# A change to a kernel

A Trainium2 kernel in raw Bass. Each change is traced through the code before it is run; then its result is given, and at the end why.

## The inputs

From the reference program:

~~~python
kernel_name = 'mk_perceiver_d4_seqx_r4_76f787'
~~~

The reference program's inputs, by name, type and shape:

~~~text
x: float32 [1, 128, 256]
ctx_1024: float32 [1, 12544, 256]
mask_BxS2_bf1: bool [1, 12544]
L0_xattn_Wq: float32 [256, 256]
L0_xattn_bq: float32 [256]
L0_xattn_Wk: float32 [256, 256]
L0_xattn_bk: float32 [256]
L0_xattn_Wv: float32 [256, 256]
L0_xattn_bv: float32 [256]
L0_xattn_Wo: float32 [256, 256]
L0_xattn_bo: float32 [256]
L0_attn_W_q: float32 [256, 256]
L0_attn_W_dkv: float32 [256, 64]
L0_attn_W_uk: float32 [64, 256]
L0_attn_W_uv: float32 [64, 256]
L0_attn_W_o: float32 [256, 256]
L0_attn_ln_gamma: float32 [64]
L0_attn_ln_beta: float32 [64]
L0_ffn_w_gate: float32 [768, 256]
L0_ffn_w_up: float32 [768, 256]
L0_ffn_w_down: float32 [256, 768]
L1_xattn_Wq: float32 [256, 256]
L1_xattn_bq: float32 [256]
L1_xattn_Wk: float32 [256, 256]
L1_xattn_bk: float32 [256]
L1_xattn_Wv: float32 [256, 256]
L1_xattn_bv: float32 [256]
L1_xattn_Wo: float32 [256, 256]
L1_xattn_bo: float32 [256]
L1_attn_w_qkv: float32 [256, 3072]
L1_attn_w_out: float32 [1024, 256]
L1_attn_b_out: float32 [256]
L1_attn_ln_gamma: float32 [256]
L1_attn_ln_beta: float32 [256]
L1_ffn_W1: float32 [8, 256, 1024]
L1_ffn_b1: float32 [8, 1024]
L1_ffn_W2: float32 [8, 1024, 256]
L1_ffn_b2: float32 [8, 256]
L1_ffn_Wr: float32 [256, 8]
L1_ffn_br: float32 [8]
L2_xattn_projection: float32 [64, 256]
L2_attn_Wqkv: float32 [16, 256, 48]
L2_attn_bqkv: float32 [16, 48]
L2_attn_Wout: float32 [256, 256]
L2_attn_bout: float32 [256]
L2_ffn_weight: float32 [256, 256]
L2_ffn_bias: float32 [256]
L3_xattn_Wq: float32 [256, 256]
L3_xattn_bq: float32 [256]
L3_xattn_Wk: float32 [256, 256]
L3_xattn_bk: float32 [256]
L3_xattn_Wv: float32 [256, 256]
L3_xattn_bv: float32 [256]
L3_xattn_Wo: float32 [256, 256]
L3_xattn_bo: float32 [256]
L3_xattn_theta: float32 [16]
L3_xattn_gate: float32 [256]
L3_attn_Wq: float32 [256, 256]
L3_attn_bq: float32 [256]
L3_attn_Wk: float32 [256, 256]
L3_attn_bk: float32 [256]
L3_attn_Wv: float32 [256, 256]
L3_attn_bv: float32 [256]
L3_attn_Wo: float32 [256, 256]
L3_attn_bo: float32 [256]
L3_ffn_Wg: float32 [4, 256]
L3_ffn_bg: float32 [4]
L3_ffn_Wi: float32 [1024, 256]
L3_ffn_Wo: float32 [256, 1024]
L3_ffn_A: float32 [4, 4, 256]
L3_ffn_B: float32 [4, 1024, 4]
~~~

## The kernel

This version passes the check below. Parts that the changes do not touch are left out, as marked.

~~~python
from contextlib import ExitStack
import numpy as np
import concourse.bass as bass
from concourse import mybir
ALU = mybir.AluOpType
ACT = mybir.ActivationFunctionType
F32 = mybir.dt.float32
F32R = mybir.dt.float32r
BF16 = mybir.dt.bfloat16
U8 = mybir.dt.uint8
U32 = mybir.dt.uint32
AX_X = mybir.AxisListType.X
ABSMAX = bass.bass_isa.ReduceOp.absmax
P = 128
S = 128
D = 256
DC = D // P
T = 12544
H = 16
DH = D // H
# ... lines 21 to 63 left out
def constants():
    p = np.arange(P)
    half = DH // 2
# ... lines 67 to 70 left out
    fill = np.where(p == 0, high, np.where(p == 1, 1e8 - high, 0.0))[:, None] * np.ones((1, P))
# ... lines 72 to 84 left out
    def after(self, ins):
        self.n += 1
        ins.then_inc(self.sem, 1)
        self.eng.wait_ge(self.sem, self.n)
class Layer:
    def __init__(self, net, name):
        self.net, self.nc, self.name = net, net.nc, name
        self.sems = {}
        self.ctx = ExitStack()
# ... lines 94 to 97 left out
    def sb(self, name, shape, dt=F32):
        return self.ctx.enter_context(self.nc.sbuf_tensor(f"{self.name}_{name}", shape, dt))
# ... lines 100 to 102 left out
        self.ps = self.ctx.enter_context(self.nc.psum_tensor(f"{self.name}_ps", [P, 8, BANK], F32))
# ... lines 104 to 109 left out
class Net:
    def __init__(self, nc, ctx, ins):
        self.nc, self.ins = nc, ins
        self.const_at, n = columns(CONSTS)
        self.const_sb = ctx.enter_context(nc.sbuf_tensor("consts", [P, n], F32))
        self.ident_bf = ctx.enter_context(nc.sbuf_tensor("ident_bf", [P, P], BF16))
# ... lines 116 to 122 stand in the diff
        self.first_loaded = nc.alloc_semaphore("x_and_consts_loaded")
    def const(self, name):
        a, b = self.const_at[name]
        return self.const_sb[:, a:b]
    def w(self, layer, name, **split):
        at = weights_at(layer)
        a, b = columns(PACKS[layer])[0][name]
        v = self.arena[:, at + a:at + b]
        return v.rearrange("p (c n) -> p c n", **split) if split else v
# ... lines 132 to 141 left out
class NormRows:
    def __init__(self, L, bank=7):
        self.L, self.net, self.bank = L, L.net, bank
# ... lines 145 to 148 left out
        self.xnT = L.sb("xnT", [P, DC, S])
    def vector(self, dve):
        L, x = self.L, self.net.x
# ... lines 152 to 158 left out
        L = self.L
# ... lines 160 to 165 left out
        L = self.L
# ... lines 167 to 171 left out
    def scalar(self, act):
        L = self.L
        act.wait_ge(L["xnT_in_psum"], 1)
        act.activation(self.xnT[:, :, :], L.ps[:, self.bank, 0:DC * P].rearrange("p (c n) -> p c n", c=DC),
                       ACT.Copy).then_inc(L["xnT_ready"], 1)
class Transposed:
    def __init__(self, L, tag, src, C, dst, bank):
        self.L, self.tag, self.src, self.C, self.dst, self.bank = L, tag, src, C, dst, bank
    def tensor(self, pe, ready, n=1):
        L, C = self.L, self.C
# ... lines 182 to 187 left out
        L, C = self.L, self.C
# ... lines 189 to 199 left out
        last = pe.matmul(out, xT[:, c, :], W[:, c, cols], start=start and c == 0, stop=stop and c == C - 1)
    return last
def project_T(pe, out, xT, W, cols):
    C = W.shape[1]
    for c in range(C):
        last = pe.matmul(out, W[:, c, cols], xT[:, c, :], start=c == 0, stop=c == C - 1, skip_group_check=True)
    return last
def wide(ap, n):
    return ap.unsqueeze(2).broadcast_to([ap.shape[0], ap.shape[1], n])
def times(ap, m):
    return ap.unsqueeze(1).broadcast_to([ap.shape[0], m, ap.shape[1]])
class SelfAttention:
# ... lines 212 to 214 left out
        self.L, self.dh, self.scale, self.causal, self.units = L, dh, scale, causal, units
# ... lines 216 to 225 left out
    def spread_vector(self, dve, u, qT):
        L, per = self.L, P // self.dh
# ... lines 228 to 233 left out
        last.then_inc(L["q_heads_ready"], 1)
    def scores(self, pe, u):
        L, per, bank = self.L, P // self.dh, u % 2 * 2
        pe.wait_ge(L["q_heads_ready"], u + 1)
        if u >= 2:
            pe.wait_ge(L[self.BANK_FREED], u - 1)
        for g in range(2):
            if self.causal:
                pe.matmul(L.ps[:, bank + g, :], L.net.ident_bf[:, :],
                          L.net.causal_bf[:, :, :].rearrange("p a b -> p (a b)"), start=True, stop=False,
                          skip_group_check=True)
# ... lines 245 to 250 left out
        L, dh = self.L, self.dh
# ... lines 252 to 259 left out
        L = self.L
# ... lines 261 to 276 left out
    def scalar(self, act):
        L = self.L
        for u in range(self.units + 1):
# ... lines 280 to 283 left out
            if u:
# ... lines 285 to 288 left out
                act.activation(self.pT[:, v % 2, 0:4, :], L.ps[:, b, :].rearrange("p (h n) -> p h n", h=4),
                               ACT.Copy).then_inc(L["pT_ready_act"], 1)
    def divide(self, dve, u):
        L, dh, width = self.L, self.dh, self.HEADS * self.dh
        dve.wait_ge(L["out_in_psum"], u + 1)
        dve.tensor_tensor(self.out[:, u * width:(u + 1) * width].rearrange("p (h n) -> p h n", n=dh),
                          L.ps[:, u % 2 * 2, 0:width].rearrange("p (h n) -> p h n", n=dh),
                          wide(self.den[:, u % 2, 1, :], dh), ALU.mult).then_inc(L["attended"], 1)
    def vector(self, dve, qT):
        L, o = self.L, self.L.order(dve, "attention_dve")
        for u in range(self.units + 1):
            if u < self.units:
# ... lines 301 to 304 left out
                dve.tensor_tensor(self.p[:, u % 2, :, :], self.scores_psum(u), wide(self.mx[:, u % 2, :], S),
                                  ALU.subtract).then_inc(L["centred"], 1)
# ... lines 307 to 320 left out
class TransposedSelfAttention(SelfAttention):
    BANK_FREED = "centred"
    def output(self, pe, u):
        L, dh = self.L, self.dh
# ... lines 325 to 331 left out
        L = self.L
# ... lines 333 to 345 left out
    def scalar(self, act):
        L = self.L
        for u in range(self.units + 1):
# ... lines 349 to 352 left out
            if u:
# ... lines 354 to 357 left out
                act.activation(self.pT[:, v % 2, :, :], L.ps[:, b:b + 2, :].rearrange("p b (h n) -> p (b h) n", h=4),
                               ACT.Copy).then_inc(L["pT_ready"], 1)
# ... lines 360 to 363 left out
    def vector(self, dve, qT):
        L, o = self.L, self.L.order(dve, "attention_dve")
        for u in range(self.units + 1):
            if u < self.units:
# ... lines 368 to 371 left out
                dve.tensor_tensor(self.p[:, u % 2, :, :], self.scores_psum(u), wide(self.mx[:, u % 2, :], S),
                                  ALU.subtract).then_inc(L["centred"], 1)
                if u + 2 < self.units:
                    self.spread_vector(dve, u + 2, qT)
            if u:
# ... lines 377 to 381 left out
                dve.tensor_tensor(p, p, wide(den[:, 1, :], S), ALU.mult).then_inc(L["p_divided"], 1)
KEYS = 2 * P
NCHUNK = T // KEYS
# ... lines 385 to 388 left out
    return ring.count(ring[j]) * i + ring[:j].count(ring[j])
def turns(eng, count, body):
# ... lines 391 to 410 stand in the diff
            if u == 6 and b:
                at["factor", b] = len(at)
            if 0 <= m < NCHUNK:
                at["scores", m, u] = len(at)
    return at
E_AT = e_order()
class CrossAttention:
    PIECES = 9
    PIECE_OPS = 7
    def __init__(self, L, causal=False, masked=False, turned=False, dequantizing=False):
        self.L, self.net, self.nc, self.dequantizing = L, L.net, L.nc, dequantizing
        self.causal, self.masked, self.turned = causal, masked, turned
        self.norm = NormRows(L, bank=ACC_BANK)
        sb = L.sb
        self.w_halves = [sb(f"w_halves{h}", [P, 2, DC, D], F32R) for h in range(2)]
        self.q_hi = sb("q_hi", [P, H, S], F32R)
        self.q_packed = [sb(f"q_packed{c}", [P, H, S], F32R) for c in range(2)]
# ... lines 428 to 430 left out
        self.k_ring = sb("k_ring", [P, K_RING, 2, DC, KEYS], F32R)
        self.v_ring = sb("v_ring", [P, V_RING, 2, H, DH + 1])
        self.k_packed = [sb(f"k_packed{c}", [P, 4, DC, KEYS], F32R) for c in range(2)]
# ... lines 434 to 442 stand in the diff
        self.qT = flat[:, 0:DC * S].rearrange("p (c n) -> p c n", n=S)
        self.qT_halves = flat[:, DC * S:3 * DC * S].rearrange("p (a c n) -> p a c n", a=2, n=S)
        self.qT_swapped = flat[:, 3 * DC * S:4 * DC * S].rearrange("p (c n) -> p c n", n=S)
# ... lines 446 to 449 left out
        self.rden = sb("rden", [S, H])
# ... lines 451 to 461 left out
        if turned:
            self.turn = sb("turn", [P, 24])
    def w(self, name, **split):
# ... lines 465 to 472 stand in the diff
            sp.wait_ge(L["ctx_split"], n - 2)
        sp.dma_start(self.ctx_chunk[n % 3][:, :, :].rearrange("p c t -> p (c t)"), self.net.ins["ctx_chunks"][n])\
          .then_inc(L[f"ctx_loaded{n % 3}"], 16)
    def pack_keys(self, sp, m, quarter):
# ... lines 477 to 482 stand in the diff
        sp.dma_start(self.k_packed[s][0:32, quarter, :, :].rearrange("p d t -> p (d t)").bitcast(F32),
                     self.k_ring[own, m % K_RING, 0, :, :].rearrange("p d t -> p (d t)").bitcast(F32))\
          .then_inc(L[f"packed{s}_{quarter}"], 16)
        sp.dma_start(self.k_packed[s][32:96, quarter, :, :].rearrange("p d t -> p (d t)").bitcast(F32),
                     self.k_ring[own, m % K_RING, :, :, :].rearrange("p a d t -> p a (d t)").bitcast(F32))\
          .then_inc(L[f"packed{s}_{quarter}"], 16)
    def load_key_mask(self, act, m):
        L, s = self.L, m % 2
        row = self.mask_dram[1:2, m * KEYS:(m + 1) * KEYS].unsqueeze(1).broadcast_to([2, H // 2, KEYS])
        act.dma_start(self.k_packed[s][98:100, :, :, :].rearrange("p q d t -> p (q d) t").bitcast(F32), row)\
           .then_inc(L[f"key_mask_loaded{s}"], 16)
    def load_mask(self, act, n):
        L, s = self.L, n % 2
        if n >= 2:
            act.wait_ge(L["fill_ready"], n - 1)
# ... lines 498 to 521 stand in the diff
        for name in ahead:
            if 0 <= i < parts(name):
                self.net.load_weights_part(sp, name, i)
            i -= parts(name)
    def sync(self, sp):
# ... lines 527 to 532 stand in the diff
            for k in range(2):
                sp.dma_start(self.mask_dram[k].rearrange("(t n) -> t n", t=NT), self.mask_rows[:, k, :])\
                  .then_inc(L["mask_stored"], 16)
            for r in range(4):
                sp.dma_start(self.fill_terms[32 * r:32 * r + 2, :].bitcast(F32), self.net.const("fill")[0:2, :])\
# ... lines 538 to 556 stand in the diff
        for c in range(DC):
            last = project_T(pe, L.ps[:, 0, c * S:(c + 1) * S], xnT, self.w("Wq", c=DC), slice(c * P, (c + 1) * P))
        if self.turned:
            for c in range(DC):
                last = project_T(pe, L.ps[:, 1, c * S:(c + 1) * S], xnT, self.w("Wq_swapped", c=DC),
                                 slice(c * P, (c + 1) * P))
        last.then_inc(L["q_in_psum"], 1)
    def pe_project(self, pe, n, part):
        if n >= NCHUNK:
            return
        L, x, (wk, wv) = self.L, self.ctx_halves[n % 3], self.w_halves
# ... lines 568 to 577 stand in the diff
                d = part
                last = pe.matmul(L.ps[:, KV_BANK, d * KEYS:(d + 1) * KEYS], wk[:, b, e, d * P:(d + 1) * P],
# ... lines 580 to 586 stand in the diff
    def pe_batch(self, pe, step, half):
        g = step // 2 - 1
        if not 0 <= g < GROUPS:
            return
        L, d, k = self.L, step % 2, half
        batch = 4 * g + 2 * d + k
        n, s = self.keys_of(g), 2 * g % K_RING
        chunks = n // KEYS
        if d == 0 and k == 0:
            pe.wait_ge(L["k_hi_ready"], 2 * g + chunks)
            if self.masked:
                pe.wait_ge(L["fill_ready"], 2 * g + chunks)
        if batch:
            pe.wait_ge(L["batch_reduced"], 2 * batch)
        if self.masked:
            for r in range(4):
                own = slice(32 * r, 32 * r + 2)
                pe.matmul(L.ps[:, M_BANK + r, 0:n], self.fill_terms[own, :], self.fill_rows[g % 2][own, 0:n],
                          start=True, stop=False, tile_position=(32 * r, 0), skip_group_check=True)
        cornered = self.causal and g == GROUPS - 1
        for r in range(4):
            own = slice(32 * r, 32 * r + 32)
            last = pe.matmul(L.ps[:, M_BANK + r, 0:n], self.q_hi[own, 8 * d + 2 * r + k, :],
                             self.k_ring[own, s:s + chunks, 0, d, :], start=not self.masked, stop=not cornered,
                             tile_position=(32 * r, 0), skip_group_check=True)
        if cornered:
            for r in range(4):
                last = pe.matmul(L.ps[:, M_BANK + r, n - P:n], self.net.ident_bf[:, :], self.net.causal_bf[:, 0, :],
                                 start=False, stop=True, skip_group_check=True)
        last.then_inc(L["batch_scored"], 1)
    def pe_unit(self, pe, m, u):
        if not 0 <= m < NCHUNK:
            return
        L, s, half, quarter = self.L, m % 2, u // 4, u % 4
        unit = E_AT["scores", m, u]
        bank = E_BANKS[unit % 2]
        q = self.q_packed[m // BLOCK % 2]
        if u == 0 and m % BLOCK == 0:
            pe.wait_ge(L["shift_loaded"], 16 * (m // BLOCK + 1))
        if half == 0:
            pe.wait_ge(L[f"packed{s}_{quarter}"], 32 * (m // 2 + 1))
        if u == 0 and self.masked:
# ... lines 629 to 634 stand in the diff
                      self.net.causal_T_bf[:, :, :].rearrange("p a b -> p (a b)"), start=True, stop=False,
                      skip_group_check=True)
        for d in range(DC):
            pair = quarter + 4 * d
            last = pe.matmul(L.ps[:, bank, d * 2 * S:(d + 1) * 2 * S],
                             self.k_packed[s][:, quarter, d, half * P:(half + 1) * P],
                             q[:, 2 * pair:2 * pair + 2, :].rearrange("p h n -> p (h n)"), start=not cornered,
                             stop=True, skip_group_check=True)
        last.then_inc(L["e_filled"], 1)
    def pe_turned(self, pe, b):
        L, unit = self.L, E_AT["turned", b]
        pe.wait_ge(L["stage_ready"], b + 1)
        if unit >= 2:
            pe.wait_ge(L["e_drained"], unit - 1)
        pe.transpose(L.ps[0:64, E_BANKS[unit % 2], 0:S], self.stage[:, :], self.net.const("identity"))\
          .then_inc(L["e_filled"], 1)
    def pe_factor(self, pe, b):
        L, unit = self.L, E_AT["factor", b]
# ... lines 653 to 660 stand in the diff
            return
        L, t = self.L, 2 * m + half
        pe.wait_ge(L["e_drained"], E_AT["scores", m, 4 * half + 3] + 1)
        if half == 0 and m and m % BLOCK == 0:
            pe.wait_ge(L["rescaled"], m // BLOCK)
        for h in range(H):
            q, col = h % 4 * 32, h // 4 * S
            at = h % 8 // 2 * 4 + h // 8 * 2 + h % 2
            last = pe.matmul(L.ps[q:q + DH + 1, ACC_BANK, col:col + S], self.v_ring[:, m % V_RING, half, h, :],
                             self.p[t % P_RING][:, at, :], start=False, stop=True, skip_group_check=True)
        last.then_inc(L["tile_attended"], 1)
    def tensor(self, pe):
        L = self.L
# ... lines 674 to 676 left out
        pe.matmul(L.ps[:, ACC_BANK, :], self.net.zeros_bf[:, 0:P], self.net.zeros_bf[:, :], start=True, stop=True,
                  skip_group_check=True)
# ... lines 679 to 685 stand in the diff
                    pe.wait_ge(L["fill_terms_loaded"], 64)
# ... lines 687 to 712 stand in the diff
        last.then_inc(L["sums_in_psum"], 1)
        self.attended.tensor(pe, L["o_ready"])
        self.attended.wait(pe)
        project(pe, L.ps[:, 2, 0:D], self.oT, self.w("Wo", c=DC), slice(0, D)).then_inc(L["y_in_psum"], 1)
    def act_unit(self, act, m, u):
        if not 0 <= m < NCHUNK:
            return
        L, t, quarter = self.L, 2 * m + u // 4, u % 4
        unit = E_AT["scores", m, u]
        if quarter == 0 and t >= P_RING:
            act.wait_ge(L["tile_attended"], t - P_RING + 1)
        act.wait_ge(L["e_filled"], unit + 1)
        act.activation(self.p[t % P_RING][:, 4 * quarter:4 * quarter + 4, :],
                       L.ps[:, E_BANKS[unit % 2], :].rearrange("p (h n) -> p h n", n=S), ACT.Exp)\
           .then_inc(L["e_drained"], 1)
    def act_drain_k(self, act, n):
        if n >= NCHUNK or self.masked:
            return
        L = self.L
        act.wait_ge(L["k_in_psum"], n + 1)
        if n >= 2:
            act.wait_ge(L["k_lo_ready"], n - 1)
# ... lines 735 to 737 left out
        last.then_inc(L["k_full_ready"], 1)
    def act_drain_v(self, act, n):
        if n >= NCHUNK:
            return
        L = self.L
        act.wait_ge(L["v_in_psum"], n + 1)
# ... lines 744 to 761 stand in the diff
        if b >= 2:
            act.wait_ge(L["rescaled"], b - 1)
        act.activation(self.factor[:, :], L.ps[:, E_BANKS[unit % 2], :], ACT.Exp).then_inc(L["e_drained"], 1)
    def scalar(self, act):
        L = self.L
# ... lines 767 to 774 left out
        if self.masked:
            act.wait_ge(L["mask_stored"], 32)
            self.load_mask(act, 0)
# ... lines 778 to 788 stand in the diff
                self.load_key_mask(act, m + 1)
            self.act_unit(act, m, 1)
            self.act_unit(act, m, 2)
            self.act_drain_k(act, step)
            if b is not None:
                self.act_turned(act, b)
            self.act_unit(act, m, 3)
            self.act_unit(act, m, 4)
# ... lines 797 to 807 stand in the diff
        self.norm.gpsimd(pool)
        def split_context(n):
            if n >= NCHUNK:
# ... lines 811 to 819 left out
            pool.tensor_tensor(lo, self.ctx_chunk[c][:, :, :], hi.bitcast(F32), ALU.subtract)\
                .then_inc(L["ctx_split"], 1)
        def split_keys(n):
# ... lines 823 to 826 left out
            pool.wait_ge(L["k_full_ready"], n + 1)
            old = n - K_RING
            if old >= 0:
                for quarter in range(4):
                    pool.wait_ge(L[f"packed{old % 2}_{quarter}"], 32 * (old // 2 + 1))
                pool.wait_ge(L["batch_scored"], 4 * (old // 2 + 1))
            pool.tensor_tensor(hi, k[:, :, :], wide(ones[:, 0:DC], KEYS), ALU.mult).then_inc(L["k_hi_ready"], 1)
            pool.wait_ge(L["k_hi_ready"], n + 1)
# ... lines 835 to 855 stand in the diff
            return
        L = self.L
# ... lines 858 to 876 left out
        L, tn, net = self.L, self.turn, self.net
# ... lines 878 to 883 left out
        for k, quarter in ((0, 0.0), (2, 0.25)):
# ... lines 885 to 896 left out
        L, tn, net = self.L, self.turn, self.net
# ... lines 898 to 903 left out
        o.after(dve.tensor_scalar(tn[:, 22:24], tn[:, 22:24], net.const("turned"), 1.0, ALU.mult, ALU.add))
# ... lines 905 to 911 left out
    def reduce_batch(self, dve, step, half):
# ... lines 913 to 915 left out
        L, d, k = self.L, step % 2, half
# ... lines 917 to 919 left out
        for v in range(2):
            dve.tensor_reduce(out[:, d, 2 * v:2 * v + 2, k], L.ps[:, M_BANK + 2 * v:M_BANK + 2 * v + 2, 0:n], AX_X,
                              ALU.max).then_inc(L["batch_reduced"], 1)
    def update_shift(self, dve, o, b):
# ... lines 924 to 930 stand in the diff
        o.after(dve.tensor_scalar(one, most, -1.0, None, ALU.mult))
        o.after(dve.scalar_tensor_tensor(two, most, -1.0, stage[:, 32:48], ALU.mult, ALU.subtract))
# ... lines 933 to 939 stand in the diff
        L, acc = self.L, self.L.ps[:, ACC_BANK, :]
        dve.wait_ge(L["tile_attended"], 2 * BLOCK * b)
        dve.wait_ge(L["e_drained"], E_AT["factor", b] + 1)
        dve.tensor_tensor(acc, acc, self.factor[:, :], ALU.mult).then_inc(L["rescaled"], 1)
    def masked_keys(self, dve, n):
        if n >= NCHUNK or not self.masked:
            return
        L = self.L
        dve.wait_ge(L["k_in_psum"], n + 1)
        if n >= 2:
            dve.wait_ge(L["k_lo_ready"], n - 1)
# ... lines 951 to 954 left out
        last.then_inc(L["k_full_ready"], 1)
# ... lines 956 to 960 left out
    def vector(self, dve):
        L, net = self.L, self.net
# ... lines 963 to 977 left out
        dve.memset(self.stage[:, 0:32], 0.0)
        o.after(dve.memset(self.maxima[:, :, :], -LARGEST))
        if self.turned:
            self.turn_factors(dve, o)
        dve.wait_ge(L["q_in_psum"], 1)
        for c in range(DC):
            o.after(dve.tensor_scalar(self.qT[:, c, :], L.ps[:, 0, c * S:(c + 1) * S], self.w("bq")[:, c:c + 1],
                                      DH ** -0.5, ALU.add, ALU.mult))
        if self.turned:
            for c in range(DC):
                o.after(dve.tensor_scalar(self.qT_swapped[:, c, :], L.ps[:, 1, c * S:(c + 1) * S],
                                          self.w("bq_swapped")[:, c:c + 1], DH ** -0.5, ALU.add, ALU.mult))
            self.turn_queries(dve, o)
# ... lines 991 to 1003 stand in the diff
            if b is not None:
                self.update_shift(dve, o, b)
            if step >= BLOCK + LAG and (step - LAG) % BLOCK == 0:
                self.rescale(dve, (step - LAG) // BLOCK)
# ... lines 1008 to 1022 left out
class LatentAttention:
    RANK = 64
    def __init__(self, L):
        self.L, self.net, self.norm = L, L.net, NormRows(L)
        sb = L.sb
# ... lines 1028 to 1036 left out
    def w(self, name, **split):
        return self.net.w(self.L.name, name, **split)
    def sync(self, sp):
        self.net.load_weights(sp, LAYERS.index(self.L.name) + 1)
    def tensor(self, pe):
        L, xnT, n = self.L, self.norm.xnT, self.RANK
# ... lines 1043 to 1045 left out
        project(pe, L.ps[:, 0, 0:n], xnT, self.w("W_dkv", c=DC), slice(0, n)).then_inc(L["lat_in_psum"], 1)
        for bank, name in ((1, "W_q"), (2, "W_q_swapped")):
# ... lines 1048 to 1052 left out
        pe.transpose(L.ps[0:n, 3, 0:S], self.lat[:, :], self.net.const("identity")).then_inc(L["latT_in_psum"], 1)
        pe.wait_ge(L["latT_ready"], 1)
        for bank, name in ((4, "W_uk"), (5, "W_uk_swapped")):
# ... lines 1056 to 1066 left out
        project(pe, L.ps[:, 6, 0:D], self.oT, self.w("W_o", c=DC), slice(0, D)).then_inc(L["y_in_psum"], 1)
    def scalar(self, act):
        L = self.L
        self.norm.scalar(act)
        act.wait_ge(L["latT_in_psum"], 1)
        act.activation(self.latT[:, :], L.ps[0:self.RANK, 3, 0:S], ACT.Copy).then_inc(L["latT_ready"], 1)
        act.wait_ge(L["v_in_psum"], 1)
        act.activation(self.v[:, :], L.ps[:, 6, 0:D], ACT.Copy).then_inc(L["v_ready"], 1)
# ... lines 1075 to 1077 left out
        L, st = self.L, self.lat_stats
# ... lines 1079 to 1085 left out
        ps, net = self.L.ps, self.net
# ... lines 1087 to 1092 left out
        L, net, st = self.L, self.net, self.lat_stats
# ... lines 1094 to 1114 left out
class CausalAttention:
    def __init__(self, L):
        self.L, self.net, self.norm = L, L.net, NormRows(L)
        sb = L.sb
# ... lines 1119 to 1123 left out
    def w(self, name, **split):
        return self.net.w(self.L.name, name, **split)
# ... lines 1126 to 1129 left out
    def tensor(self, pe):
        L, xnT = self.L, self.norm.xnT
# ... lines 1132 to 1140 left out
        project(pe, L.ps[:, 6, 0:D], xnT, self.w("Wv", c=DC), slice(0, D)).then_inc(L["v_in_psum"], 1)
# ... lines 1142 to 1146 left out
        project(pe, L.ps[:, 6, 0:D], self.oT, self.w("Wout", c=DC), slice(0, D)).then_inc(L["y_in_psum"], 1)
    def scalar(self, act):
        L = self.L
# ... lines 1150 to 1158 left out
        L, net = self.L, self.net
# ... lines 1160 to 1174 left out
class WideAttention:
    HEADS, WIDTH = 32, 32
    INNER = HEADS * WIDTH
    IC = INNER // P
    def __init__(self, L):
        self.L, self.net, self.norm = L, L.net, NormRows(L)
        sb, IC = L.sb, self.IC
# ... lines 1182 to 1187 left out
    def w(self, name, **split):
        return self.net.w(self.L.name, name, **split)
# ... lines 1190 to 1195 left out
        L, st = self.L, self.y_stats
# ... lines 1197 to 1202 left out
    def tensor(self, pe):
        L, xnT, IC = self.L, self.norm.xnT, self.IC
# ... lines 1205 to 1208 left out
        for bank in range(2 * IC // 4):
# ... lines 1210 to 1213 left out
        for b in range(2):
            at = 2 * self.INNER + b * BANK
            project(pe, L.ps[:, 4 + b, :], xnT, qkv, slice(at, at + BANK)).then_inc(L["v_in_psum"], 1)
# ... lines 1217 to 1221 left out
        project(pe, L.ps[:, 6, 0:D], self.oT, self.w("w_out", c=IC), slice(0, D)).then_inc(L["y_in_psum"], 1)
    def scalar(self, act):
        L = self.L
# ... lines 1225 to 1231 left out
        act.activation(self.v[:, 0:BANK], L.ps[:, 4, :], ACT.Copy).then_inc(L["v_ready"], 1)
        self.att.scalar(act)
    def vector(self, dve):
        L, net, st = self.L, self.net, self.y_stats
# ... lines 1236 to 1257 left out
class QuantizedGatedLayer:
    I = 768
    IC = I // P
    def __init__(self, L):
        self.L, self.net, self.norm = L, L.net, NormRows(L)
        sb, I = L.sb, self.I
        self.turned = {"w_gate": sb("w_gateT", [P, DC, I]), "w_up": sb("w_upT", [P, DC, I]),
                       "w_down": sb("w_downT", [P, self.IC, D])}
# ... lines 1266 to 1275 left out
    def tensor(self, pe):
        L = self.L
# ... lines 1278 to 1293 left out
        for bank, name in ((2, "w_up"), (4, "w_gate")):
# ... lines 1295 to 1299 left out
        project(pe, L.ps[:, 6, 0:D], self.oT, self.turned["w_down"], slice(0, D)).then_inc(L["y_in_psum"], 1)
# ... lines 1301 to 1305 left out
        L = self.L
# ... lines 1307 to 1319 left out
        L = self.L
# ... lines 1321 to 1326 left out
        L, sc = self.L, self.scales
# ... lines 1328 to 1336 left out
        L, net, I = self.L, self.net, self.I
# ... lines 1338 to 1359 left out
class ExpertLayer:
    E, HID = 8, 1024
    HC = HID // P
    def __init__(self, L):
        self.L, self.net, self.norm = L, L.net, NormRows(L)
        sb, E = L.sb, self.E
# ... lines 1366 to 1372 left out
        L, E, ins = self.L, self.E, self.net.ins
# ... lines 1374 to 1381 left out
    def tensor(self, pe):
        L, xnT, E = self.L, self.norm.xnT, self.E
# ... lines 1384 to 1414 left out
    def scalar(self, act):
        L, E = self.L, self.E
# ... lines 1417 to 1431 left out
    def vector(self, dve):
        L, net, E, r = self.L, self.net, self.E, self.route
# ... lines 1434 to 1440 left out
        dve.tensor_scalar(r[:, 3, :], r[:, 0, :], r[:, 1, 0:1], None, ALU.subtract).then_inc(L["logits_centred"], 1)
# ... lines 1442 to 1455 left out
class FeatureAttention:
# ... lines 1457 to 1462 left out
        self.L, self.net, self.norm = L, L.net, NormRows(L)
        sb, M = L.sb, self.M
        self.ctxT = [sb(f"ctxT{c}", [P, DC, self.TILES * P]) for c in range(4)]
        self.ctx = [sb(f"ctx{c}", [P, self.TILES, D + 1]) for c in range(4)]
# ... lines 1467 to 1471 left out
    def sync(self, sp):
        L, ins = self.L, self.net.ins
        ctxT = ins["ctxT"].rearrange("(c p) t -> p c t", p=P)
        ctx = ins["ctx"].rearrange("(j p) d -> p j d", p=P)
# ... lines 1476 to 1488 left out
        L = self.L
# ... lines 1490 to 1493 left out
    def tensor(self, pe):
        L, M, proj = self.L, self.M, self.net.w(self.L.name, "projection", c=DC)
# ... lines 1496 to 1503 left out
        pe.matmul(L.ps[:, 2, :], self.net.zeros_bf[:, 0:P], self.net.zeros_bf[:, :], start=True, stop=True,
                  skip_group_check=True)
# ... lines 1506 to 1534 left out
        L, M = self.L, self.M
# ... lines 1536 to 1550 left out
        L, net = self.L, self.net
# ... lines 1552 to 1560 left out
class Float8Layer:
    MOST = 448.0
    def __init__(self, L):
        self.L, self.net, self.norm = L, L.net, NormRows(L)
        sb = L.sb
        self.scales = sb("scales", [P, 2, 8])
        self.work = sb("work", [P, DC * D])
        self.unit = sb("unit", [P, DC * D])
# ... lines 1569 to 1575 left out
        L = self.L
# ... lines 1577 to 1584 left out
        L = self.L
# ... lines 1586 to 1590 left out
    def quantize(self, dve, o, k, out, src):
        L, sc, n = self.L, self.scales, src.shape[1]
        work, unit = self.work[:, 0:n], self.unit[:, 0:n]
# ... lines 1594 to 1605 left out
        dve.tensor_tensor(out, work, unit, ALU.subtract).then_inc(L["quantized"], 1)
    def vector(self, dve):
        L, net, sc = self.L, self.net, self.scales
# ... lines 1609 to 1621 left out
class LinearAttention:
    def __init__(self, L):
        self.L, self.net, self.norm = L, L.net, NormRows(L)
        sb = L.sb
# ... lines 1626 to 1633 left out
    def tensor(self, pe):
        L, xnT = self.L, self.norm.xnT
# ... lines 1636 to 1647 left out
        L = self.L
# ... lines 1649 to 1654 left out
        L, net, t = self.L, self.net, self.qkvT
# ... lines 1656 to 1684 left out
class AdaptedExpertLayer:
    E, HID, R = 4, 1024, 4
    HC = HID // P
    def __init__(self, L):
        self.L, self.net, self.norm = L, L.net, NormRows(L)
        sb, E, F = L.sb, self.E, self.HID
# ... lines 1691 to 1700 left out
    def w(self, name, **split):
        return self.net.w(self.L.name, name, **split)
# ... lines 1703 to 1705 left out
        L = self.L
# ... lines 1707 to 1713 left out
    def tensor(self, pe):
        L, xnT, E = self.L, self.norm.xnT, self.E
# ... lines 1716 to 1718 left out
        project(pe, L.ps[:, 6, 0:E], xnT, self.w("Wg", c=DC), slice(0, E)).then_inc(L["logits_in_psum"], 1)
        project_T(pe, L.ps[:, 7, 0:S], xnT, self.w("A", c=DC), slice(0, P)).then_inc(L["low_in_psum"], 1)
# ... lines 1721 to 1735 left out
        project(pe, L.ps[:, 6, 0:D], self.hT, self.w("Wo", c=self.HC), slice(0, D)).then_inc(L["y_in_psum"], 1)
    def scalar(self, act):
        L = self.L
        self.norm.scalar(act)
        act.wait_ge(L["low_in_psum"], 1)
        act.activation(self.lowT[:, :], L.ps[:, 7, 0:S], ACT.Copy).then_inc(L["lowT_ready"], 1)
# ... lines 1742 to 1755 left out
        L, net, E, r = self.L, self.net, self.E, self.route
# ... lines 1757 to 1788 left out
def kernel_body(nc, ins, out):
    with ExitStack() as ctx:
        net = Net(nc, ctx, ins)
        with Layer(net, "setup") as L:
# ... lines 1793 to 1801 left out
                pool.memset(net.zeros_bf[:, :], 0.0)
            @block.vector
# ... lines 1804 to 1810 stand in the diff
            "L0_xattn": lambda L: CrossAttention(L, causal=True, dequantizing=True),
            "L0_attn": LatentAttention,
            "L0_ffn": QuantizedGatedLayer,
            "L1_xattn": lambda L: CrossAttention(L, masked=True),
# ... lines 1815 to 1850 left out
def packed(g):
# ... lines 1852 to 1912 left out
def kernel(**inputs):
# ... lines 1914 to 1917 left out
    ins = {k[3:]: nc.dram_tensor(k, v.shape, mybir.dt.from_np(v.dtype), kind="ExternalInput").ap()
# ... lines 1919 to 1923 left out
~~~

## The check

Each version is built for the chip and then run in the instruction-level simulator with its race detector on. The run must end, and the outputs must be finite and agree with the reference within bounds. A version can fail by a data race, a semaphore race, a deadlock, NaN or inf, wrong values, a read of memory that it has not written, or a refusal by the build. The simulator fills memory that was never written with NaN and refuses most reads of bytes that still belong to an earlier tile.

## Change 1, to the kernel above

~~~diff
--- before.py
+++ after.py
@@ -116,7 +116,7 @@
         self.causal_bf = ctx.enter_context(nc.sbuf_tensor("causal_bf", [P, 4, P], BF16))
         self.causal_T_bf = ctx.enter_context(nc.sbuf_tensor("causal_T_bf", [P, 4, P], BF16))
         self.zeros_bf = ctx.enter_context(nc.sbuf_tensor("zeros_bf", [P, BANK], BF16))
-        self.spread = ctx.enter_context(nc.sbuf_tensor("spread", [H, H, 32], F32))
+        self.spread = ctx.enter_context(nc.sbuf_tensor("spread", [2 * H, H, 32], F32R))
         self.x = ctx.enter_context(nc.sbuf_tensor("x_rows", [S, D], F32))
         self.arena = ctx.enter_context(nc.sbuf_tensor("weights", [P, ARENA], F32))
         self.loaded = [nc.alloc_semaphore(f"{n}_weights_loaded") for n in LAYERS]
@@ -391,20 +391,23 @@
     with eng.Fori(0, count - 1) as i:
         body(i, False)
     body(count - 1, True)
-LAG = 7
 GROUPS = -(-NCHUNK // 2)
 BLOCK = 4
+LAG = BLOCK + 3
 BLOCKS = -(-NCHUNK // BLOCK)
 STEPS = NCHUNK + LAG + 1
-K_RING, V_RING, P_RING = 8, 9, 3
+K_RING, V_RING, P_RING = LAG + 1, LAG + 2, 3
+V_APART = LAG - 1
 E_BANKS, M_BANK, KV_BANK, ACC_BANK = (0, 1), 2, 6, 7
 def turn_step(b):
-    return min(4 * b + 6, 2 * GROUPS + 2)
+    return min(BLOCK * b + LAG - 1, 2 * GROUPS + 2)
+def block_turned(step):
+    return next((b for b in range(BLOCKS) if turn_step(b) == step), None)
 def e_order():
     at, n = {}, 0
     for step in range(STEPS):
         m = step - LAG
-        b = next((b for b in range(BLOCKS) if turn_step(b) == step), None)
+        b = block_turned(step)
         for u in range(8):
             if u == 3 and b is not None:
                 at["turned", b] = len(at)
@@ -434,9 +437,9 @@
         self.p_ring = sb("p_ring", [P, P_RING, H, S])
         self.p = [self.p_ring[:, c, :, :] for c in range(P_RING)]
         self.maxima = sb("maxima", [S, 4, H])
-        self.shift = sb("shift", [S, 2, H])
+        self.shift = sb("shift", [S, 3, H])
         self.stage = sb("stage", [S, 64])
-        self.stage_T = sb("stage_T", [64, S])
+        self.stage_T = sb("stage_T", [64, S], F32R)
         self.factor = sb("factor", [P, 4 * S])
         self.q_pairs = self.p_ring[:, 0:2, :, :]
         flat = self.p[2].rearrange("p h n -> p (h n)")
@@ -465,8 +468,8 @@
         return self.net.w(self.L.name, name, **split)
     def keys_of(self, g):
         return min(2 * KEYS, T - 2 * KEYS * g)
-    def e_bank(self, *unit):
-        return E_BANKS[E_AT[unit] % 2]
+    def v_bank(self, n):
+        return E_BANKS[1] if n < V_APART else KV_BANK
     def load_context(self, sp, n):
         L = self.L
         if n >= 3:
@@ -477,6 +480,7 @@
         L, s = self.L, m % 2
         if quarter == 0:
             sp.wait_ge(L["k_lo_ready"], m + 1)
+            sp.wait_ge(L["tails_filled"], 64)
         if m >= 2:
             sp.wait_ge(L["e_filled"], E_AT["scores", m - 2, 4 + quarter] + 1)
         own = slice(32 * quarter, 32 * quarter + 32)
@@ -498,24 +502,39 @@
         act.dma_start(self.mask_chunk[s][:, :],
                       self.mask_dram[0:1, n * KEYS:(n + 1) * KEYS].broadcast_to([P, KEYS]))\
            .then_inc(L[f"mask_loaded{s}"], 16)
-    def pack_queries(self, sp):
-        L = self.L
-        sp.wait_ge(L["q_packed_cleared"], 2)
-        if self.masked:
-            for c in range(2):
-                sp.dma_start(self.q_packed[c][98:100, :, :].bitcast(F32), times(self.net.const("fill")[0:2, :], H))\
-                  .then_inc(L["q_packed_ready"], 16)
-        sp.wait_ge(L["q_heads_ready"], 3)
-        for quarter in range(4):
-            own = slice(32 * quarter, 32 * quarter + 32)
-            def heads(a):
-                return a.rearrange("r (c h) n -> r c (h n)", c=DC)[:, :, 2 * quarter * S:(2 * quarter + 2) * S]
-            for c in range(2):
-                packed = self.q_packed[c][:, :, :].bitcast(F32)
-                sp.dma_start(heads(packed[0:32, :, :]), heads(self.q_pairs[own, 1, :, :])).then_inc(L["q_packed_ready"], 16)
-                sp.dma_start(heads(packed[32:96, :, :]), self.q_pairs[own, :, :, :]
-                             .rearrange("r a (c h) n -> r a c (h n)", c=DC)[:, :, :, 2 * quarter * S:(2 * quarter + 2) * S])\
-                  .then_inc(L["q_packed_ready"], 16)
+    def load_shift(self, sp, b):
+        L = self.L
+        sp.wait_ge(L["e_drained"], E_AT["turned", b] + 1)
+        sp.dma_start(self.q_packed[b % 2][96:98, :, :].bitcast(F32), self.stage_T[32:64, :].bitcast(F32))\
+          .then_inc(L["shift_loaded"], 16)
+    def fill_tails(self, sp):
+        L, tail = self.L, slice(96, P)
+        for c in range(2):
+            sp.dma_start(self.q_packed[c][tail, :, :].bitcast(F32), times(self.net.const("fill")[tail, :], H))\
+              .then_inc(L["tails_filled"], 16)
+        for c in range(2):
+            sp.dma_start(self.k_packed[c][tail, :, :, :].rearrange("p q d t -> p (q d t)")
+                         .rearrange("p (a n) -> p a n", n=P).bitcast(F32), times(self.net.const("ones")[tail, :], H))\
+              .then_inc(L["tails_filled"], 16)
+    def pack_queries(self, act, quarter):
+        L = self.L
+        own = slice(32 * quarter, 32 * quarter + 32)
+        def heads(a):
+            return a.rearrange("r (c h) n -> r c (h n)", c=DC)[:, :, 2 * quarter * S:(2 * quarter + 2) * S]
+        if quarter == 0:
+            act.wait_ge(L["q_heads_ready"], 2)
+            act.wait_ge(L["q_copied"], 1)
+            act.wait_ge(L["tails_filled"], 64)
+            if self.masked:
+                for c in range(2):
+                    act.dma_start(self.q_packed[c][98:100, :, :].bitcast(F32), times(self.net.const("fill")[0:2, :], H))\
+                       .then_inc(L["q_packed_ready"], 16)
+        for c in range(2):
+            packed = self.q_packed[c][:, :, :].bitcast(F32)
+            act.dma_start(heads(packed[0:32, :, :]), heads(self.q_pairs[own, 1, :, :])).then_inc(L["q_packed_ready"], 16)
+            act.dma_start(heads(packed[32:96, :, :]), self.q_pairs[own, :, :, :]
+                          .rearrange("r a (c h) n -> r a c (h n)", c=DC)[:, :, :, 2 * quarter * S:(2 * quarter + 2) * S])\
+               .then_inc(L["q_packed_ready"], 16)
     def weight_parts(self, sp, step):
         ahead = ["L0_attn", QUANTIZED] if self.dequantizing else [LAYERS[LAYERS.index(self.L.name) + 1]]
         i = step - 4
@@ -527,6 +546,7 @@
         L, ins = self.L, self.net.ins
         for n in range(3):
             self.load_context(sp, n)
+        self.fill_tails(sp)
         if self.masked:
             sp.dma_start(self.mask_u8[:, :], ins["mask_rows"]).then_inc(L["mask_u8_loaded"], 16)
             sp.wait_ge(L["mask_rows_ready"], 2)
@@ -538,19 +558,15 @@
                   .then_inc(L["fill_terms_loaded"], 16)
             sp.wait_ge(L["mask_stored"], 32)
         for step in range(STEPS):
-            m = step - LAG + 1
+            m, b = step - LAG + 1, block_turned(step)
+            if 0 <= m < NCHUNK:
+                for quarter in range(4):
+                    self.pack_keys(sp, m, quarter)
+            if b is not None:
+                self.load_shift(sp, b)
             if step + 3 < NCHUNK:
                 self.load_context(sp, step + 3)
-            if step == 1:
-                self.pack_queries(sp)
             self.weight_parts(sp, step)
-            if step == LAG - 2:
-                sp.wait_ge(L["k_packed_ones"], 2)
-                for quarter in range(4):
-                    self.pack_keys(sp, 0, quarter)
-            if 0 < m < NCHUNK:
-                for quarter in range(4):
-                    self.pack_keys(sp, m, quarter)
     def pe_queries(self, pe):
         L, xnT = self.L, self.norm.xnT
         pe.wait_ge(L["xnT_ready"], 1)
@@ -568,10 +584,15 @@
         terms = [(a, b, e) for a, b in ((0, 0), (0, 1), (1, 0)) for e in range(DC)]
         if part == 0:
             pe.wait_ge(L["ctx_split"], n + 1)
-            if n:
+            if 1 <= n <= V_APART:
+                pe.wait_ge(L["k_full_ready"], n)
+            if n > V_APART:
                 pe.wait_ge(L["v_drained"], n)
         if part == 2:
-            pe.wait_ge(L["k_full_ready"], n + 1)
+            if 1 <= n < V_APART:
+                pe.wait_ge(L["v_drained"], n)
+            if n >= V_APART:
+                pe.wait_ge(L["k_full_ready"], n + 1)
         for a, b, e in terms:
             start, stop = (a, b, e) == terms[0], (a, b, e) == terms[-1]
             if part < 2:
@@ -580,7 +601,7 @@
                                  x[:, a, e, :], start=start, stop=stop, skip_group_check=True)
             else:
                 t = part - 2
-                last = pe.matmul(L.ps[:, KV_BANK, t * D:(t + 1) * D], x[:, a, e, t * P:(t + 1) * P], wv[:, b, e, :],
+                last = pe.matmul(L.ps[:, self.v_bank(n), t * D:(t + 1) * D], x[:, a, e, t * P:(t + 1) * P], wv[:, b, e, :],
                                  start=start, stop=stop, skip_group_check=True)
         if part % 2:
             last.then_inc(L["k_in_psum" if part == 1 else "v_in_psum"], 1)
@@ -629,6 +650,8 @@
             pe.wait_ge(L[f"key_mask_loaded{s}"], 16 * (m // 2 + 1))
         if unit >= 2:
             pe.wait_ge(L["e_drained"], unit - 1)
+        if unit == 1:
+            pe.wait_ge(L["v_drained"], V_APART)
         cornered = self.causal and m == NCHUNK - 1 and half == 1
         if cornered:
             pe.matmul(L.ps[:, bank, :], self.net.ident_bf[:, :],
@@ -653,8 +676,8 @@
         pe.wait_ge(L["e_drained"], max(unit - 1, E_AT["turned", b] + 1))
         for i in range(4):
             last = pe.matmul(L.ps[:, E_BANKS[unit % 2], i * S:(i + 1) * S],
-                             self.net.spread[:, 4 * i:4 * i + 4, :].rearrange("p h n -> p (h n)"), self.stage_T[0:H, :],
-                             start=True, stop=True, skip_group_check=True)
+                             self.net.spread[:, 4 * i:4 * i + 4, :].rearrange("p h n -> p (h n)"),
+                             self.stage_T[0:2 * H, :], start=True, stop=True, skip_group_check=True)
         last.then_inc(L["e_filled"], 1)
     def pe_attend(self, pe, m, half):
         if not 0 <= m < NCHUNK:
@@ -679,7 +702,7 @@
         pe.wait_ge(L["w_halves_ready"], 2)
         for step in range(STEPS):
             m = step - LAG
-            b = next((b for b in range(BLOCKS) if turn_step(b) == step), None)
+            b = block_turned(step)
             if step == 2:
                 pe.wait_ge(L["q_heads_ready"], 1)
                 if self.masked:
@@ -687,26 +710,44 @@
             if m == 0:
                 pe.wait_ge(L["q_packed_ready"], 16 * (18 if self.masked else 16))
                 pe.wait_ge(L["v_ones_ready"], 1)
-            self.pe_unit(pe, m, 0)
-            self.pe_project(pe, step, 0)
-            self.pe_unit(pe, m, 1)
-            self.pe_project(pe, step, 1)
-            self.pe_unit(pe, m, 2)
-            self.pe_batch(pe, step, 0)
-            self.pe_attend(pe, m - 1, 0)
-            self.pe_attend(pe, m - 1, 1)
-            if b is not None:
-                self.pe_turned(pe, b)
-            self.pe_unit(pe, m, 3)
-            self.pe_unit(pe, m, 4)
-            self.pe_project(pe, step, 2)
-            self.pe_unit(pe, m, 5)
-            self.pe_project(pe, step, 3)
-            if b:
-                self.pe_factor(pe, b)
-            self.pe_unit(pe, m, 6)
-            self.pe_batch(pe, step, 1)
-            self.pe_unit(pe, m, 7)
+            if step < NCHUNK:
+                self.pe_unit(pe, m, 0)
+                self.pe_project(pe, step, 0)
+                self.pe_unit(pe, m, 1)
+                self.pe_project(pe, step, 1)
+                self.pe_unit(pe, m, 2)
+                self.pe_batch(pe, step, 0)
+                self.pe_attend(pe, m - 1, 0)
+                self.pe_attend(pe, m - 1, 1)
+                if b is not None:
+                    self.pe_turned(pe, b)
+                self.pe_unit(pe, m, 3)
+                self.pe_unit(pe, m, 4)
+                self.pe_project(pe, step, 2)
+                self.pe_unit(pe, m, 5)
+                self.pe_project(pe, step, 3)
+                if b:
+                    self.pe_factor(pe, b)
+                self.pe_unit(pe, m, 6)
+                self.pe_batch(pe, step, 1)
+                self.pe_unit(pe, m, 7)
+            else:
+                self.pe_unit(pe, m, 0)
+                self.pe_unit(pe, m, 1)
+                self.pe_attend(pe, m - 1, 0)
+                self.pe_unit(pe, m, 2)
+                if b is not None:
+                    self.pe_turned(pe, b)
+                self.pe_unit(pe, m, 3)
+                self.pe_batch(pe, step, 0)
+                self.pe_attend(pe, m - 1, 1)
+                self.pe_unit(pe, m, 4)
+                self.pe_unit(pe, m, 5)
+                if b:
+                    self.pe_factor(pe, b)
+                self.pe_unit(pe, m, 6)
+                self.pe_batch(pe, step, 1)
+                self.pe_unit(pe, m, 7)
         pe.wait_ge(L["sums_ready"], 1)
         for i in range(4):
             last = pe.transpose(L.ps[:, 0, i * S:(i + 1) * S], self.sums[:, i, :], self.net.const("identity"))
@@ -744,18 +785,14 @@
         if n >= V_RING:
             act.wait_ge(L["tile_attended"], 2 * (n - V_RING) + 2)
         act.activation(self.v_ring[:, n % V_RING, :, :, 0:DH].rearrange("p t h n -> p (t h) n"),
-                       L.ps[:, KV_BANK, :].rearrange("p (m n) -> p m n", n=DH), ACT.Copy)\
+                       L.ps[:, self.v_bank(n), :].rearrange("p (m n) -> p m n", n=DH), ACT.Copy)\
            .then_inc(L["v_drained"], 1)
     def act_turned(self, act, b):
         L, unit = self.L, E_AT["turned", b]
         act.wait_ge(L["e_filled"], unit + 1)
         if b:
             act.wait_ge(L["shift_loaded"], 16 * b)
-        act.activation(self.stage_T[:, :], L.ps[0:64, E_BANKS[unit % 2], 0:S], ACT.Copy)\
-           .then_inc(L["e_drained"], 1)
-        act.wait_ge(L["e_drained"], unit + 1)
-        act.dma_start(self.q_packed[b % 2][96:98, :, :].bitcast(F32), self.stage_T[32:64, :])\
-           .then_inc(L["shift_loaded"], 16)
+        act.activation(self.stage_T[:, :], L.ps[0:64, E_BANKS[unit % 2], 0:S], ACT.Copy).then_inc(L["e_drained"], 1)
     def act_factor(self, act, b):
         L, unit = self.L, E_AT["factor", b]
         act.wait_ge(L["e_filled"], unit + 1)
@@ -778,11 +815,12 @@
             self.load_mask(act, 1)
         for step in range(STEPS):
             m = step - LAG
-            b = next((b for b in range(BLOCKS) if turn_step(b) == step), None)
-            if step == 2:
-                act.wait_ge(L["q_packed_cleared"], 2)
+            b = block_turned(step)
+            if step == LAG - 4:
+                act.wait_ge(L["q_heads_ready"], 1)
+                act.activation(self.q_pairs[:, 1, :, :], self.q_hi[:, :, :].bitcast(F32), ACT.Copy)\
+                   .then_inc(L["q_copied"], 1)
             if self.masked and step == LAG - 1:
-                act.wait_ge(L["k_packed_ones"], 2)
                 self.load_key_mask(act, 0)
             self.act_unit(act, m, 0)
             if self.masked and 0 < m + 1 < NCHUNK:
@@ -797,11 +835,13 @@
             if self.masked and 2 <= step + 2 < NCHUNK:
                 self.load_mask(act, step + 2)
             self.act_unit(act, m, 5)
-            self.act_drain_v(act, step)
             if b:
                 self.act_factor(act, b)
             self.act_unit(act, m, 6)
+            self.act_drain_v(act, step)
             self.act_unit(act, m, 7)
+            if 0 <= step - (LAG - 4) < 4:
+                self.pack_queries(act, step - (LAG - 4))
         self.attended.scalar(act)
     def gpsimd(self, pool):
         L, ones = self.L, self.net.const("ones")
@@ -835,21 +875,11 @@
             pool.tensor_tensor(lo, k[:, :, :], hi.bitcast(F32), ALU.subtract).then_inc(L["k_lo_ready"], 1)
         split_context(0)
         split_context(1)
-        tail = slice(96, P)
-        pool.wait_ge(L["ctx_split"], 2)
-        for c in range(2):
-            pool.memset(self.q_packed[c][tail, :, :].bitcast(F32), 0.0).then_inc(L["q_packed_cleared"], 1)
-            pool.wait_ge(L["q_packed_cleared"], c + 1)
         pool.memset(self.v_ring[:, :, :, :, DH:DH + 1].rearrange("p r t h n -> p (r t h) n"), 1.0)\
             .then_inc(L["v_ones_ready"], 1)
         for step in range(NCHUNK):
             split_context(step + 2)
             split_keys(step)
-            if step == 2:
-                pool.wait_ge(L["k_lo_ready"], step + 1)
-                for c in range(2):
-                    pool.memset(self.k_packed[c][tail, :, :, :].bitcast(F32), 1.0).then_inc(L["k_packed_ones"], 1)
-                    pool.wait_ge(L["k_packed_ones"], c + 1)
     def dequantize(self, dve, o, i):
         piece, op = divmod(i, self.PIECE_OPS)
         if not 0 <= piece < self.PIECES:
@@ -924,7 +954,7 @@
         L, stage, first = self.L, self.stage, b % 2
         most = self.maxima[:, 3 * (1 - first), :]
         one, two = stage[:, 32:48].bitcast(F32R), stage[:, 48:64].bitcast(F32R)
-        dve.wait_ge(L["batch_reduced"], 8 * min(2 * b + 2, GROUPS))
+        dve.wait_ge(L["batch_reduced"], 8 * min(BLOCK // 2 * (b + 1), GROUPS))
         o.after(dve.tensor_reduce(most, self.maxima[:, first:first + 3, :].rearrange("p s h -> p h s"), AX_X, ALU.max))
         if b:
             dve.wait_ge(L["e_filled"], E_AT["turned", b - 1] + 1)
@@ -933,7 +963,10 @@
         last = dve.tensor_tensor(self.shift[:, b % 2, :], stage[:, 32:48], stage[:, 48:64], ALU.add)
         if b:
             o.after(last)
-            last = dve.tensor_tensor(stage[:, 0:H], self.shift[:, b % 2, :], self.shift[:, 1 - b % 2, :], ALU.subtract)
+            delta = self.shift[:, 2, :]
+            o.after(dve.tensor_tensor(delta, self.shift[:, b % 2, :], self.shift[:, 1 - b % 2, :], ALU.subtract))
+            o.after(dve.tensor_copy(stage[:, 0:H].bitcast(F32R), delta))
+            last = dve.tensor_tensor(stage[:, H:2 * H], delta, stage[:, 0:H], ALU.subtract)
         last.then_inc(L["stage_ready"], 1)
         dve.wait_ge(L["stage_ready"], b + 1)
     def rescale(self, dve, b):
@@ -991,13 +1024,13 @@
         o.after(dve.tensor_copy(self.qT_halves[:, 0, :, :].bitcast(F32R), self.qT[:, :, :]))
         o.after(dve.tensor_tensor(self.qT_halves[:, 1, :, :].bitcast(F32R), self.qT[:, :, :],
                                   self.qT_halves[:, 0, :, :], ALU.subtract))
-        for half, q in ((0, self.q_hi), (1, self.q_pairs[:, 0, :, :]), (0, self.q_pairs[:, 1, :, :])):
+        for half, q in ((0, self.q_hi), (1, self.q_pairs[:, 0, :, :])):
             for c in range(DC):
                 last = dve.tensor_tensor(q[:, c * HPB:(c + 1) * HPB, :], times(self.qT_halves[:, half, c, :], HPB),
                                          wide(net.const("head16"), S), ALU.mult)
             last.then_inc(L["q_heads_ready"], 1)
         for step in range(STEPS):
-            b = next((b for b in range(BLOCKS) if turn_step(b) == step + 1), None)
+            b = block_turned(step + 1)
             self.masked_keys(dve, step)
             self.reduce_batch(dve, step, 0)
             self.reduce_batch(dve, step, 1)
@@ -1804,7 +1837,8 @@
             def _(dve):
                 dve.wait_ge(net.first_loaded, 32)
                 dve.tensor_copy(net.ident_bf[:, :], net.const("identity"))
-                dve.tensor_copy(net.spread[:, :, :], wide(net.const("identity")[0:H, 0:H], 32))
+                dve.tensor_tensor(net.spread[:, :, :], wide(net.const("identity")[0:2 * H, 0:H], 32),
+                                  wide(net.const("identity")[0:2 * H, H:2 * H], 32), ALU.add)
                 dve.tensor_copy(net.causal_bf[:, :, :], times(net.const("causal"), 4))
                 dve.tensor_copy(net.causal_T_bf[:, :, :], times(net.const("causal_T"), 4))
         steps = {
~~~

### Trace

1. Hunks in order.
 - `spread` becomes [32,16,32] F32R.
 - `LAG`, the rings and `turn_step` become formulas; `V_APART` and `block_turned` are new.
 - `shift` gains a row and `stage_T` becomes F32R.
 - `v_bank` puts V chunks below `V_APART` in PSUM bank 1.
 - `pack_keys` waits on `tails_filled`.
 - `load_shift` moves to SP, `fill_tails` is new on SP, and `pack_queries` moves to ACT.
 - The SP loop is reordered.
 - `pe_project` gets new waits and the new bank; `pe_unit` gains a `v_drained` wait.
 - `pe_factor` contracts 32 rows.
 - The PE tail steps get a new order.
 - `act_drain_v` moves after unit 6, and ACT copies `q_hi` into `q_pairs`.
 - The Pool memsets of the tails go, with `q_packed_cleared` and `k_packed_ones`.
 - `update_shift` writes the delta as a high and a low half.
 - The third DVE query write goes.
 - The setup of `spread` changes.

2. Constants. T=12544 and KEYS=256 give NCHUNK=49, GROUPS=25, BLOCKS=13. LAG=4+3=7, K_RING=8, V_RING=9, STEPS=57: all as before. `turn_step(b)` is min(4b+6,52), unchanged. `batch_reduced` waits 8·min(2(b+1),25), unchanged. V_APART=6.

3. Delta halves. `spread` at row r, column h is identity[r,h]+identity[r,16+h], so it is 1 at r=h and r=16+h, and the matmul sums high and low. Both operands are F32R on partitions 0–31. For b=0, `dve.memset(self.stage[:, 0:32], 0.0)` covers both halves. For b>0, `o.after` orders delta, high, low, and the existing `e_filled` wait protects `stage` from the earlier transpose. Closed. Growth is 64 bytes in `shift`; `spread` keeps 2048 bytes per partition.

4. Tails. Four DMAs of 16 give 64. The q tail takes rows 96–127 of `fill`, which are 0 because only p=0 and p=1 are nonzero. The k tail is 4·2·256=2048 columns viewed as 16×128; the width of `ones` is in left-out lines. ACT waits 64 in `pack_queries` quarter 0 (end of step 3), before its mask rows and before `load_key_mask` at step 6. SP waits 64 in `pack_keys(0)` at step 6, before `load_shift(0)` in the same step. PE inherits the order through `packed` and `q_packed_ready`. The removed waits are covered.

5. Queries. ACT writes `q_pairs[:,1]` at step 3 after `q_heads_ready` 1, while DVE writes only `q_pairs[:,0]`. The DMAs wait for `q_heads_ready` 2 and `q_copied` 1. They number 4·2·2=16, plus 2 when masked: PE's 16 or 18 fits. `p[0]` is rewritten only after `e_filled` from units that follow that PE wait. Closed.

6. `load_shift`. SP waits for `e_drained` of the turned unit; the next `act_turned` waits for `shift_loaded` 16·b before overwriting `stage_T`. Can SP hang? At step 6 it needs PE's step-6 transpose, whose context was loaded three SP steps earlier and whose `stage_ready` comes from DVE step 5. At step 50 (b=11), DVE step 49 needs 192 reductions, from groups 0–23, finished at step 49. At step 52 it needs 200, from batches through step 51. No cycle.

7. PE tail. At step 51, batch 0 still precedes `attend(43,1)`. DVE reduces both batches of step 51, updates shift 12, then waits `tile_attended` 88, which PE reaches without the result of that rescale. At step 52 `attend(44,0)` waits `rescaled` 11, supplied by that DVE step. ACT unit 4 needs tile 2m−2, attended before PE's unit 2. The E order still matches `e_order`. No hang.

8. `act_drain_v` after unit 6. PE's unit 6 follows project part 3 and does not need this drain; the next chunk's part 0 does, later. The ring slot needs chunk n−9, attended by step n−1. Closed.

9. Bank 6 and bank 1 between chunks.
 - n=1..6, part 0 waits `k_full_ready` n: the previous K is out of bank 6.
 - n=1..5, part 2 waits `v_drained` n: the previous V is out of bank 1.
 - n=6, part 2 waits `k_full_ready` 7 and writes bank 6.
 - n≥7, part 0 waits `v_drained` n.
 - Unit 0 is `turned` 0 in bank 0; unit 1 is the first score in bank 1 and waits `v_drained` 6. The handover to scores is closed.

10. Who uses bank 1 before V chunk 0? `pe_queries` does when `self.turned`: it writes `L.ps[:, 1, c * S:(c + 1) * S]` with `Wq_swapped`. DVE reads it in `self.qT_swapped[:, c, :], L.ps[:, 1, ...]` after `q_in_psum`. What makes PE wait for that read? In the old kernel the next write of bank 1 was score unit 1 at step 7, behind `stage_ready` and so behind all the query work.

11. Following PE in the new kernel: queries, `q_in_psum`, zero matmul, `w_halves_ready` 2, step 0. Part 0 with n=0 waits only `ctx_split` 1; both new waits there need n≥1. Part 2 with n=0 matches neither `1 <= n < V_APART` nor `n >= V_APART`. So `self.v_bank(0)`, bank 1 columns 0–511, is written after only K parts 0 and 1. The swapped queries occupy columns 0–255 of the same bank.

12. Can another semaphore close it? The first printed PE wait on query work is `q_heads_ready` 1 at step 2, two steps too late. `ctx_split` comes from Pool's split of the loaded context, which is not printed as depending on queries. The producer of `w_halves_ready` is left out. DVE's lines from the stage memset to the head products are printed, and no such increment stands between the bank-1 reads and the loop; if it is on DVE before them, it orders nothing here. If on another engine, a link to these reads would have to be in an unseen line.

13. Is the overlap only formal? In a turned layer DVE runs `turn_factors` before it waits `q_in_psum`, then drains bank 0, then bank 1. PE has 12 K matmuls in front of V. PE can therefore write bank 1 before or during DVE's read. The Trainium skill's PSUM page says a TensorE write and a VectorE read of one bank and quadrant at once collide, and that nothing arbitrates. Bank order has to come from a semaphore, and no printed one supplies it.

14. Does a turned layer run? The two printed cross-attention entries are causal and masked; the later entries of `steps` are left out. The class carries `turned` code, a `Wq_swapped` weight and a `turned` constant, so a later such layer is likely. With `turned` false, `pe_queries` uses bank 0 only, and nothing conflicts.

15. Weighing. The packing, tails, shift, factor and tail-order changes close. The one open access is the first V projection into bank 1 against DVE's read of the swapped queries. It depends on an unseen layer entry and on no unseen wait ordering it. If it fails, a PSUM race comes first, with wrong queries as its consequence.

Verdict before the run: it fails with a data race (chance of passing: 36 in 100).

### Result

The version failed with a data race.

~~~text
PsumBankConflict: PSUM bank conflict (core 0): DVE READ(L3_xattn_ps) and the earlier PE WRITE(L3_xattn_ps) both use PSUM bank 1, partitions 0-31, and nothing orders them: the earlier instruction is PE instruction #9307 and engine DVE is only synchronized with PE instructions through #9282.
Prior Instruction I-23432 :  PE Matmult out=[dt.float32@L3_xattn_ps_set+768:[[4096, 128], [1, 256]]] in=[dt.float32r@L3_xattn_w_halves1_set+256:[[1024, 128], [1, 256]], dt.float32r@L3_xattn_ctx_halves0_set+896:[[1024, 128], [1, 128]]] start_tensor_calc=False stop_tensor_calc=True tile_size=(128, 128) tile_position=(0, 0)  update:S[L3_xattn_v_in_psum]++1
Current Instruction I-22821 : DVE TensorScalarPtr wait:S[L3_xattn_mid_dve]>=27 out=[dt.float32@L3_xattn_p_ring_set+4864:[[6144, 128], [1, 128]]] in=[dt.float32@L3_xattn_ps_set+512:[[4096, 128], [1, 128]], dt.float32@weights_set+9476:[[9736, 128], [1, 1]], 0.25] op0=AluOpType.add reverse0=False op1=AluOpType.mult reverse1=False apply_transpose=False is_tensor_scalar_addr=False is_scalar_tensor_tensor=False is_tensor_tensor_scan=False negate_second_output=False  update:S[L3_xattn_mid_dve]++1
~~~

## Trying a fix

Steps 10 to 13 found it. The PE write at `L3_xattn_ps` offset 768 is bank 1, V chunk 0 part 3; #9307 minus #9282 is the zero matmul plus 24 projection matmuls. The DVE read at offset 512 drains swapped queries. Part 2 needs a wait on DVE.

~~~diff
--- before.py
+++ after.py
@@ -590,4 +590,6 @@
                 pe.wait_ge(L["v_drained"], n)
         if part == 2:
+            if n == 0 and self.turned:
+                pe.wait_ge(L["q_heads_ready"], 1)
             if 1 <= n < V_APART:
                 pe.wait_ge(L["v_drained"], n)
~~~

The first `q_heads_ready` increment follows both bank-1 reads, each closed by `o.after`, so parts 2 and 3 of chunk 0 start after them. PE has already given `q_in_psum`, and the printed DVE query work needs no V result, so no cycle appears. PE already makes this wait at step 2. The remaining risk is a left-out wait inside `turn_queries`, or a second fault that this race hid in the late layer or after it. Chance of passing: 88 in 100.

The patched version passed the check.

The pass confirms the missing order between the first V projection and DVE's reads of the swapped queries; the patched version was not run on a chip. The patch cures the fault with more order than needed: in turned layers, V chunk 0 also waits for `turn_queries` and the `q_hi` products, so that overlap goes. The bank move stays. Alternatively, `pe_queries` and its DVE reader could both use `M_BANK`, whose next printed writer is the first batch of step 2, behind PE's `q_heads_ready` wait there.

## Why change 1 failed

The deciding rule is the Trainium skill's PSUM page's: engines must be ordered per bank and quadrant, even where their bytes differ. Before the change, V used bank 6, and the next writer of bank 1 was score unit 1, behind the `q_heads_ready` wait of PE's step 2. On a chip the two accesses can collide, or V can overwrite swapped queries before they are read.

The trace in hindsight. Step 11 decided it, with n=0 matching neither new wait in part 2; steps 10, 12 and 13 hold with it. Step 12 calls DVE's lines printed, while the body of `turn_queries`, called among them, is not printed in full; the passing run shows that nothing in it blocks the added wait. Step 14 guessed that a turned layer runs, and the message's `L3_xattn` settles it. Step 12 also left the producer of `w_halves_ready` open; the message shows that no unseen wait orders the pair.

To carry over. When a PSUM output moves to another bank, list every earlier user of that bank, optional modes and prologue included, and check that the first trip, which matches none of the new waits, still waits for the last reader.
